# A change to a kernel

A Trainium2 kernel in raw Bass. Each change is traced through the code before it is run; then its result is given, and at the end why.

## The kernel

This version passes the check below. Parts that the changes do not touch are left out, as marked.

~~~python
import math
from contextlib import ExitStack
import concourse.bass as bass
from concourse import mybir
F32 = mybir.dt.float32
BF16 = mybir.dt.bfloat16
I32 = mybir.dt.int32
ALU = mybir.AluOpType
ACT = mybir.ActivationFunctionType
AX = mybir.AxisListType
def flamingo_two_layers(
    nc: bass.Bass,
# ... lines 13 to 24 left out
    g_res: bass.AP,
    g_init: bass.AP,
    w_int8: bass.AP,
    out: bass.AP,
):
    NB, S, C = x.shape
    NP, CC = ctx_2048.shape[1:]
    P = 128
    T = S // P
    KT = C // P
    H = 16
    D = C // H
    HU = H // 2
# ... lines 38 to 43 left out
    KM = KR + 3
    VW = 32
    HG = 4
    NG = H // HG
    HS = NG * NKT * 2
    SR = 3
    PR = 8
    assert HS % SR == 0 and HS % PR == 0 and H * T % HS == 8
    SCALE = D ** -0.5
# ... lines 53 to 64 stand in the diff
    with ExitStack() as ctx:
        def sb(name, shape, dt=F32):
            return ctx.enter_context(nc.sbuf_tensor(name, shape, dt))
        def ps(name, shape, dt=F32):
            return ctx.enter_context(nc.psum_tensor(name, shape, dt))
        def sem(name):
            return ctx.enter_context(nc.semaphore(name))
        xs = sb("xs", [P, NB, T, C])
# ... lines 73 to 75 left out
        onesb = sb("onesb", [P, P], BF16)
        ones2 = sb("ones2", [P, S])
        mhalf = sb("mhalf", [P, NB * T])
        iota_i = sb("iota_i", [P, S], I32)
        iota_s = sb("iota_s", [P, S])
        iota_pi = sb("iota_pi", [P, 1], I32)
        iota_p = sb("iota_p", [P, 1])
# ... lines 83 to 100 left out
        q6 = sb("q6", [P, 4, HU, S], BF16)
        k6 = sb("k6", [P, 4, HU, KEYP], BF16)
        v = sb("v", [P, 2, NKT, H, VW])
# ... lines 104 to 107 left out
        neg = sb("neg", [P, 2, T, HU])
        negp = sb("negp", [P, 2, T, 3, HU], BF16)
        negT = sb("negT", [3 * HU, S], BF16)
# ... lines 111 to 118 left out
        mv1 = sb("mv1", [P, NB * T, 2])
        mx1 = sb("mx1", [P, NB * T])
        mn1 = sb("mn1", [P, NB * T])
        lens_i = sb("lens_i", [NB, NP], I32)
# ... lines 123 to 131 stand in the diff
        st_ps = [ps(f"st_ps{i}", [P, 512]) for i in range(SR)]
        ms_ps = [ps(f"ms_ps{i}", [P, 512]) for i in range(2)]
        pv_ps = ps("pv_ps", [P, 512])
        misc = ps("misc", [P, 512])
        aux = ps("aux", [P, 512])
# ... lines 137 to 140 left out
        st_w0 = stage[:, 10 * C:12 * C].rearrange("p (o c) -> p o c", c=C)
        st_w1 = stage[:, 12 * C:14 * C].rearrange("p (o c) -> p o c", c=C)
        st_tmp = stage[:, 14 * C:16 * C].rearrange("p (o c) -> p o c", c=C)
# ... lines 144 to 149 stand in the diff
        def again(lo, n, shape):
            return stage[:, lo:lo + n].rearrange(shape, t=T, c=C)
        yq = [again(i * T * C, T * C, "p (t c) -> p t c") for i in range(2)]
# ... lines 153 to 163 left out
        m2_ps = [st_ps[2], aux]
        outb = xn
        mvt = sb("mvt", [P, T, 2])
        rs = sb("rs", [P, T])
        rs1 = sb("rs1", [P, NB * T])
        nm1 = sb("nm1", [P, NB * T])
        am1 = sb("am1", [P, NB * T])
        am2 = sb("am2", [P, NB * T])
# ... lines 172 to 177 left out
        d_w = sem("d_w")
        d_x = [sem(f"d_x{i}") for i in range(2)]
        d_cx = [sem(f"d_cx{i}") for i in range(2)]
# ... lines 181 to 186 stand in the diff
        s_set_v = sem("s_set_v")
        s_set_a = sem("s_set_a")
        s_stat0 = sem("s_stat0")
# ... lines 190 to 196 left out
        s_free = [sem("s_mfree"), sem("s_afree")]
        s_ms = sem("s_ms")
        s_red = sem("s_red")
        s_negc = sem("s_negc")
        s_st = sem("s_st")
        s_exp = sem("s_exp")
        s_pv = sem("s_pv")
# ... lines 204 to 210 stand in the diff
        s_cxp = sem("s_cxp")
        s_vcx = sem("s_vcx")
        s_std = sem("s_std")
        s_glob = sem("s_glob")
# ... lines 215 to 239 left out
        def wait(e, semaphore, value):
            if not isinstance(value, int) or value > 0:
                e.wait_ge(semaphore, value)
        def own_wait(e, semaphore, value):
            e.wait_ge(semaphore, value)
            e.sem_inc(s_waits)
        def live(b):
# ... lines 247 to 253 stand in the diff
        LOOP0, LOOP1 = 2, NB - 6
        def job_no(b, name):
            bank, at = JOBS[name][:2]
            mine = [(u, off) for m, u, _, off in JOBS.values() if m == bank]
            if isinstance(b, int):
# ... lines 259 to 261 left out
        def wait_full(e, b, name):
            e.wait_ge(s_full[JOBS[name][0]], job_no(b, name) + 1)
        def wait_taken(e, b, name):
            e.wait_ge(s_free[JOBS[name][0]], job_no(b, name) + 1)
        def own_wait_full(e, b, name):
            own_wait(e, s_full[JOBS[name][0]], job_no(b, name) + 1)
        def own_wait_taken(e, b, name):
            own_wait(e, s_free[JOBS[name][0]], job_no(b, name) + 1)
# ... lines 270 to 273 left out
        def iterations(e, body, setup={}):
            for b in range(FIRST, LOOP0):
                body(b // 2, b % 2)
                if b in setup:
                    setup[b]()
            with e.Fori(LOOP0 // 2, LOOP1 // 2) as i:
                body(i, 0)
# ... lines 281 to 287 stand in the diff
        STACK = 2 * SLOTS * 16
        block = ctx.enter_context(nc.Block())
        def sync_attention(sp):
            sp.dma_start(st_qkv, w_qkv.rearrange("(o p) c -> p o c", p=P)).then_inc(d_w0, 16)
            sp.dma_start(xs[:, 0, :, :], x_rows[0]).then_inc(d_x[0], 16)
            for dst, src in (
                (gates[:, 0:2], g_xattn.partition_broadcast(P)),
                (gates[:, 2:4], g_ffn.partition_broadcast(P)),
                (bias_p[:, :], b_proj.partition_broadcast(P)),
                (bias_0[:, :], b_ternary.partition_broadcast(P)),
                (ginit[:, :], g_init[0:C].partition_broadcast(P)),
            ):
                sp.dma_start(dst, src).then_inc(d_w0, 16)
            sp.dma_start(cx[0:NP, 0, :], ctx_2048[0]).then_inc(d_cx[0], 16)
            sp.dma_start(xs[:, 1, :, :], x_rows[1]).then_inc(d_x[1], 16)
# ... lines 303 to 310 left out
            ):
                sp.dma_start(dst, src).then_inc(d_w, 16)
            for k in range(KT):
                sp.dma_start(gres_c[:, k:k + 1], g_res[k * P:(k + 1) * P].rearrange("(p o) -> p o", o=1)).then_inc(d_w, 16)
            sp.dma_start(cx[0:NP, 1, :], ctx_2048[1]).then_inc(d_cx[1], 16)
            def stack(B, par, m):
                r = 2 * par + m
                U = B * 2 + m
                wait(sp, s_st, (U - 3) * (HS // 2))
                for part, steps in ((0, 1), (1, 3), (2, 4)):
                    sp.wait_ge(s_split, U * 4 + steps)
                    for slot in range(SLOTS):
                        rows = slice(slot * D, slot * D + D)
                        if Q_PART[slot] == part:
                            sp.dma_start(q6[rows, r, :, :], parts[:, m, part, 0:S]).then_inc(d_stack[r], 16)
                        if K_PART[slot] == part:
                            sp.dma_start(k6[rows, r, :, 0:KEYS], parts[:, m, part, S:FC]).then_inc(d_stack[r], 16)
            def body(i, par):
                b, opp = i * 2 + par, 1 - par
                if live(b + 5):
# ... lines 331 to 340 stand in the diff
                    own_wait(sp, s_vcx, b + 2)
                    sp.wait_ge(s_u, (b + 1) * 4 + 3)
                    sp.dma_start(cx[0:NP, opp, :], ctx_2048[b + 3]).then_inc(d_cx[opp], 16)
                if live(b + 2):
                    stack(b + 2, par, 1)
            iterations(sp, body)
        def pool_attention(pool):
            pool.memset(ident[:, :], 0.0).then_inc(s_const, 1)
            pool.memset(identb[:, :], 0.0).then_inc(s_const, 1)
            pool.wait_ge(s_const, 2)
            for m in (ident, identb):
                pool.affine_select(out=m[:, :], in_=m[:, :], compare_op=ALU.not_equal, fill=1.0, base=0,
                                   pattern=[[-1, P]], channel_multiplier=1).then_inc(s_const, 1)
            pool.memset(ones[:, :], 1.0).then_inc(s_const, 1)
            pool.memset(ones2[:, :], 1.0).then_inc(s_const, 1)
            pool.memset(onesb[:, :], 1.0).then_inc(s_const, 1)
            for c, value in enumerate((128.0 - ROUND, -ROUND, -128.0)):
                pool.memset(cst[:, c:c + 1], value).then_inc(s_const, 1)
            pool.memset(mv23[:, :, :, :], 1.0).then_inc(s_const, 1)
            pool.memset(gath[:, :, :], 1.0).then_inc(s_const, 1)
            pool.memset(mhalf[:, :], -0.5).then_inc(s_const, 1)
            pool.iota(iota_i[:, :], pattern=[[1, S]], base=0, channel_multiplier=0).then_inc(s_const, 1)
            pool.iota(iota_pi[:, :], pattern=[[0, 1]], base=0, channel_multiplier=1).then_inc(s_const, 1)
            pool.wait_ge(s_const, 15)
            pool.tensor_copy(iota_s[:, :], iota_i[:, :]).then_inc(s_const, 1)
            pool.tensor_copy(iota_p[:, :], iota_pi[:, :]).then_inc(s_const, 1)
            pool.memset(k6[0:KR, :, :, KEYS:KEYP], 0.0).then_inc(s_const, 1)
            pool.wait_ge(s_const, 18)
            pool.memset(k6_ones[:, KON // 2:], ONES_PAIR).then_inc(s_const, 1)
            pool.wait_ge(s_const, 19)
# ... lines 371 to 379 stand in the diff
                    own_wait(pool, s_csq, B + 1)
                    pool.tensor_scalar(csq[0:NP, 1:2], csq[0:NP, 0:1], 1.0 / CC, RMS_EPS, ALU.mult, ALU.add).then_inc(s_u, 1)
                    pool.wait_ge(s_u, c + 1)
# ... lines 383 to 389 stand in the diff
                if live(b + 3):
                    B = b + 3
                    own_wait(pool, s_stat0, (B + 1) * 4)
                    pool.tensor_scalar(rn0[:, 0, :], mv0[:, :, 1], 1.0, LN_EPS, ALU.mult, ALU.add).then_inc(s_rn0, 1)
# ... lines 394 to 396 left out
                    pool.tensor_tensor(rn0[:, 1, :], rn0[:, 0, :], mhalf[:, 0:T], ALU.pow).then_inc(s_rn0, 1)
                    pool.wait_ge(s_rn0, B * 3 + 2)
                    pool.tensor_tensor(rn0[:, 2, :], rn0[:, 1, :], mv0[:, :, 0], ALU.mult).then_inc(s_rn0, 1)
# ... lines 400 to 410 stand in the diff
                        c = (b + 2) * 8 + m * 4
                        own_wait_taken(pool, b, "q")
                        own_wait_taken(pool, b, "kcT")
                        own_wait_taken(pool, b, "k")
                        if live(b + 1):
                            own_wait(pool, d_stack[2 * opp + m], (i + (par + 1) // 2) * STACK + STACK)
                        pool.tensor_scalar(parts[:, m, 0, :], f, 1.0, 0.0, ALU.mult, ALU.add).then_inc(s_split, 1)
                        own_wait(pool, s_split, c + 1)
                        pool.tensor_tensor(f, f, parts[:, m, 0, :], ALU.subtract).then_inc(s_split, 1)
                        own_wait(pool, s_split, c + 2)
                        pool.tensor_scalar(parts[:, m, 1, :], f, 1.0, 0.0, ALU.mult, ALU.add).then_inc(s_split, 1)
                        own_wait(pool, s_split, c + 3)
                        pool.tensor_tensor(parts[:, m, 2, :], f, parts[:, m, 1, :], ALU.subtract).then_inc(s_split, 1)
            iterations(pool, body)
        def tensor_attention(pe):
            pe.wait_ge(s_const, N_EARLY)
            pe.wait_ge(d_w0, N_W0 * 16)
            for k in range(KT):
                for o in range(3 * C // P):
                    bank, at = (st_ps[k], o) if o < 4 else (st_ps[2], k * 2 + o - 4)
                    mm = pe.transpose(bank[:, at * P:(at + 1) * P], st_qkv[:, o, k * P:(k + 1) * P], ident[:, :])
            mm.then_inc(s_set_pe, 1)
            def setup():
                pe.wait_ge(d_w, N_W * 16)
                for bank, src in ((ms_ps[0], st_proj), (ms_ps[1], st_in), (pv_ps, st_w1)):
                    for k in range(KT):
                        for o in range(C // P):
                            mm = pe.transpose(bank[:, k * C + o * P:k * C + (o + 1) * P], src[:, o, k * P:(k + 1) * P], ident[:, :])
# ... lines 439 to 444 left out
                for o in range(C // P):
                    mm = pe.matmul(ms_ps[0][:, o * P:(o + 1) * P], ones[:, :], st_tmp[:, o, 0:P], start=True, stop=True)
                mm.then_inc(s_set_pe, 1)
                pe.wait_ge(s_set_v, 25)
                for o in range(C // P):
                    for k in range(KT):
                        pe.transpose(pv_ps[:, :].bitcast(BF16)[:, k * C + o * P:k * C + (o + 1) * P],
                                     w0b[:, o, k * P:(k + 1) * P], identb[:, :])
                        mm = pe.transpose(ms_ps[1][:, :].bitcast(BF16)[:, k * C + o * P:k * C + (o + 1) * P],
                                          w1b[:, o, k * P:(k + 1) * P], identb[:, :])
                mm.then_inc(s_set_pe, 1)
                pe.wait_ge(s_set_v, 27)
                pe.wait_ge(s_k6, 1)
                pe.wait_ge(s_const, N_CONST)
            def body(i, par):
                b, opp = i * 2 + par, 1 - par
                def scores_t(u):
# ... lines 462 to 466 left out
                    for j in range(2):
                        h = (g * HG + pair * 2 + j) % HU
                        mm = pe.matmul(st_ps[u % SR][:, j * S:(j + 1) * S], k6[0:KM, r, h, k * P:(k + 1) * P],
                                       q6[0:KM, r, h, :], start=True, stop=True)
                    mm.then_inc(s_st, 1)
                def scores(B, pB, iB, h, t):
                    r = 2 * pB + h // HU
                    if h % HU == 0 and t == 0:
                        pe.wait_ge(d_stack[r], iB * STACK + STACK)
                    wait(pe, s_red, (B * H + h) * T + t - 1)
                    pe.matmul(ms_ps[t][:, 0:KEYS], q6[0:KR, r, h % HU, t * P:(t + 1) * P],
                              k6[0:KR, r, h % HU, 0:KEYS], start=True, stop=True).then_inc(s_ms, 1)
                def attend(B, pB, w):
                    g, k = w // NKT, w % NKT
                    pe.wait_ge(s_exp, B * HS + 2 * w + 2)
                    if k == 0:
# ... lines 483 to 488 stand in the diff
                                       probs[0:rows, (2 * w + j // 2) % PR, j % 2 * S:(j % 2 + 1) * S],
                                       start=(k == 0), stop=(k == NKT - 1), skip_group_check=True)
                    mm.then_inc(s_pv, 1)
                def make(name, part, off):
                    bank, _, parts_of, _ = JOBS[name]
                    if part == 0:
                        wait(pe, s_free[bank], job_no(b, name))
                    x0, x1 = part // KT, part % KT
                    if name == "xT":
                        pe.wait_ge(s_xn, (b + 3) * 2)
                        for t in range(T):
                            for k in range(KT):
                                mm = pe.transpose(misc[:, k * S + t * P:k * S + (t + 1) * P],
                                                  xn[:, par, t, k * P:(k + 1) * P], ident[:, :])
                    elif name in ("q", "k"):
# ... lines 504 to 508 left out
                        mm = pe.matmul(misc[:, x0 * S:(x0 + 1) * S], wqkvT[:, x1, at:at + P], xnT[:, par, x1, :],
                                       start=(x1 == 0), stop=(x1 == KT - 1), skip_group_check=True)
                    elif name == "v":
                        mm = pe.matmul(misc[:, x0 * C:(x0 + 1) * C], xnT[:, opp, x1, x0 * P:(x0 + 1) * P],
                                       wqkvT[:, x1, 2 * C:3 * C], start=(x1 == 0), stop=(x1 == KT - 1), skip_group_check=True)
                    elif name == "proj":
                        if part == 0:
                            wait_taken(pe, b, "aT")
                        mm = pe.matmul(misc[:, x0 * C:(x0 + 1) * C], attnT[:, x1, x0 * P:(x0 + 1) * P],
                                       wprojT[:, x1, :], start=(x1 == 0), stop=(x1 == KT - 1), skip_group_check=True)
                    elif name == "kcT":
                        pe.wait_ge(s_cxp, b + 3)
                        for m in range(2):
                            mm = pe.transpose(aux[:, m * P:m * P + NP], cxp[0:NP, m * P:(m + 1) * P], ident[0:NP, 0:NP])
                    elif name in ("neg0", "neg1"):
                        m = int(name[3])
                        pe.wait_ge(s_negc, ((b + off) * 2 + m) * 4 + 4)
                        for t in range(T):
                            mm = pe.transpose(aux[:, :].bitcast(BF16)[0:3 * HU, t * P:(t + 1) * P],
                                              negp[:, m, t, :, :].rearrange("p a h -> p (a h)"), identb[:, :])
                    elif name[0] == "o":
                        g = int(name[1])
                        pe.wait_ge(s_oT, (b + off) * NG + g + 1)
                        for t in range(T):
                            mm = pe.transpose(aux[:, t * P:(t + 1) * P], oT[:, t * P:(t + 1) * P], ident[:, :])
                    elif name == "aT":
                        wait_taken(pe, b, "o3")
                        for t in range(T):
# ... lines 537 to 545 stand in the diff
                    for nxt, h, t in which:
                        if nxt and live(b + 1):
                            scores(b + 1, opp, i + (par + 1) // 2, h, t)
                        elif not nxt and live(b):
                            scores(b, par, i, h, t)
                for u in range(HS):
# ... lines 552 to 557 left out
                            make(name, u - at, off)
                    if u == 1 and live(b - 1):
                        attend(b - 1, opp, NG * NKT - 1)
# ... lines 561 to 567 stand in the diff
            dve.wait_ge(s_const, N_EARLY)
            dve.wait_ge(s_set_a, 1)
            for vec, gate in ((bias_p, 0), (bias_0, 2)):
                dve.tensor_scalar(vec[:, :], vec[:, :], tg[:, gate:gate + 1], None, ALU.mult).then_inc(s_set_v, 1)
            dve.tensor_scalar(ginit[:, :], ginit[:, :], BCOEF, None, ALU.mult).then_inc(s_set_v, 1)
            def weights_qkv():
                dve.wait_ge(s_set_pe, 1)
                for k in range(KT):
                    for a in range(4):
                        dve.tensor_copy(wqkvT[:, k, a * P:(a + 1) * P].rearrange("p (d h) -> p d h", h=HU),
# ... lines 578 to 580 left out
            def setup():
# ... lines 582 to 584 left out
                dve.tensor_tensor_scan(ends[:, :], ones[0:NB, 0:NP], lens[:, :], -1.0, ALU.mult, ALU.add).then_inc(s_set_v, 1)
                dve.wait_ge(s_set_v, 6)
                dve.tensor_scalar(lens[:, :], ends[:, :], 0.0, float(S), ALU.is_lt, ALU.mult).then_inc(s_set_v, 1)
                dve.wait_ge(s_set_v, 7)
                dve.tensor_tensor(ends[:, :], ends[:, :], lens[:, :], ALU.add).then_inc(s_set_v, 1)
                dve.wait_ge(s_set_pe, 3)
                dve.tensor_copy(wprojT[:, :, :], ms_ps[0][:, :].rearrange("p (k c) -> p k c", c=C)).then_inc(s_set_v, 1)
                for k in range(KT):
                    ins = dve.tensor_scalar(winT[:, k, :], ms_ps[1][:, k * C:(k + 1) * C], gres_c[:, k:k + 1], None, ALU.mult)
                ins.then_inc(s_set_v, 1)
                dve.wait_ge(s_set_pe, 5)
# ... lines 596 to 607 left out
                dve.tensor_scalar(small[:, 6:7], small[:, 1:2], 0.5, None, ALU.mult).then_inc(s_set_v, 1)
                dve.tensor_scalar(small[:, 7:8], small[:, 1:2], -0.5, None, ALU.mult).then_inc(s_set_v, 1)
                for o in range(C // P):
                    ins = dve.tensor_scalar(st_tmp[:, o, 0:P], ident[:, :], small[:, 2 + o:3 + o], None, ALU.mult)
                ins.then_inc(s_set_v, 1)
                for o in range(C // P):
                    ins = dve.tensor_scalar(st_in[:, o, :], w1t[:, o, :], small[:, 4 + o:5 + o], 127.0, ALU.mult, ALU.min)
                ins.then_inc(s_set_v, 1)
                dve.wait_ge(s_set_v, 20)
                dve.tensor_scalar(st_in, st_in, -127.0, ROUND, ALU.max, ALU.add).then_inc(s_set_v, 1)
                dve.wait_ge(s_set_v, 21)
                dve.tensor_scalar(w1b, st_in, -ROUND, None, ALU.add).then_inc(s_set_v, 1)
# ... lines 620 to 622 left out
                dve.tensor_tensor(w0b, st_proj, st_w0, ALU.subtract).then_inc(s_set_v, 1)
                dve.wait_ge(s_set_pe, 7)
                dve.tensor_scalar(w1s[:, :], ms_ps[0][:, 0:C], tg[:, 3:4], None, ALU.mult).then_inc(s_set_v, 1)
                dve.wait_ge(s_set_pe, 8)
                dve.tensor_copy(w0T[:, :, :], pv_ps[:, :].bitcast(BF16)[:, 0:KT * C].rearrange("p (k c) -> p k c", c=C))
                dve.tensor_copy(w1q[:, :, :], ms_ps[1][:, :].bitcast(BF16)[:, 0:KT * C].rearrange("p (k c) -> p k c", c=C)).then_inc(s_set_v, 1)
            def body(i, par):
                b, opp = i * 2 + par, 1 - par
                def maximum(B, h, t):
                    m = h // HU
                    if h % HU == 0 and t == 0 and live(B - 1):
                        dve.wait_ge(s_negc, ((B - 1) * 2 + m) * 4 + 4)
# ... lines 635 to 653 stand in the diff
                    dve.reciprocal(rcp[:, :, :], o4[:, :, :, D]).then_inc(s_rcp, 1)
                    dve.wait_ge(s_rcp, B * NG + g + 1)
                    dve.tensor_tensor(attn[:, :, g * HG * D:(g + 1) * HG * D].rearrange("p t (j d) -> p t j d", d=D),
                                      o4[:, :, :, 0:D], rcp[:, :, :].unsqueeze(3).broadcast_to([P, T, HG, D]),
                                      ALU.mult).then_inc(s_free[1], 1)
                def maxima(which):
                    for nxt, h, t in which:
                        if nxt and live(b + 1):
                            maximum(b + 1, h, t)
                        elif not nxt and live(b):
                            maximum(b, h, t)
                for u in range(HS):
                    first, *others = maxima_of(u)
                    maxima([first])
                    if u == 2 and live(b + 3):
                        dve.wait_ge(d_x[opp], (i + (par + 3) // 2) * 16 + 16)
                        if live(b + 2):
                            own_wait(dve, s_rn0, (b + 3) * 3)
                        for t in range(T):
                            dve.bn_stats(bn[:, t, :], xs[:, b + 3, t, :]).then_inc(s_stat0, 1)
                    if u == 4 and live(b + 3):
                        own_wait(dve, s_stat0, (b + 3) * 4 + 2)
                        for t in range(T):
                            dve.bn_aggr(mv0[:, t, :], bn[:, t, :]).then_inc(s_stat0, 1)
                    if u == 5 and live(b - 1):
# ... lines 679 to 688 stand in the diff
                        dve.scalar_tensor_tensor(xs[:, b - 1, :, :], misc[:, :].rearrange("p (t c) -> p t c", c=C), tg[:, 0:1],
                                                 xs[:, b - 1, :, :], ALU.mult, ALU.add).then_inc(s_free[0], 1)
                    if u == 14 and live(b - 1):
                        own_wait_taken(dve, b, "proj")
# ... lines 693 to 739 stand in the diff
            def setup():
                act.wait_ge(s_set_v, 27)
            def body(i, par):
                b, opp = i * 2 + par, 1 - par
                def exp(u):
                    act.wait_ge(s_st, b * HS + u + 1)
                    wait(act, s_pv, b * (HS // 2) + (u - PR) // 2 + 1)
                    act.activation(probs[:, u % PR, :], st_ps[u % SR][:, :], ACT.Exp).then_inc(s_exp, 1)
                def neg_rows(B, pB, m, waits):
                    wait_full(act, b, f"neg{m}")
                    if waits:
                        act.wait_ge(d_neg[2 * par + 1 - m], i * 16 + 16)
                    act.copy(negT[:, :], aux[:, :].bitcast(BF16)[0:3 * HU, 0:S]).then_inc(s_free[1], 1)
                    own_wait_taken(act, b, f"neg{m}")
                    act.dma_start(q6[KR:KM, 2 * pB + m, :, :], negT[:, :]).then_inc(d_neg[2 * pB + m], 16)
                def copy_o(B, g):
                    act.wait_ge(s_pv, (B * NG + g + 1) * NKT)
                    if not (isinstance(b, int) and B * NG + g == 0):
                        wait_full(act, b - (g == 3), f"o{(g - 1) % NG}")
                    act.copy(oT[:, :], pv_ps[:, 0:S]).then_inc(s_oT, 1)
                for u in range(HS):
                    if u == 1 and live(b + 2):
                        wait_full(act, b, "xT")
                        act.copy(xnT[:, par, :, :], misc[:, :].rearrange("p (k r) -> p k r", r=S)).then_inc(s_free[0], 1)
# ... lines 764 to 772 left out
                    if u == 6 and live(b + 2):
# ... lines 774 to 776 left out
                        act.mul(qk[:, :, 0:S], misc[:, :].rearrange("p (m r) -> p m r", m=2), SCALE).then_inc(s_free[0], 1)
                    if u == 6 and live(b - 1):
                        wait_full(act, b, "aT")
                        act.copy(attnT[:, :, :], aux[:, :].rearrange("p (k r) -> p k r", r=S)).then_inc(s_free[1], 1)
                    if u == 8 and live(b):
                        neg_rows(b, par, 1, True)
                    if u == 10 and live(b + 2):
# ... lines 784 to 786 left out
                        for m in range(2):
                            ins = act.copy(cxp[0:NP, m * P:(m + 1) * P].rearrange("p (d h) -> p d h", h=HU),
                                           cx[0:NP, par, m * P:(m + 1) * P].rearrange("p (h d) -> p d h", d=D))
                        ins.then_inc(s_cxp, 1)
                    if u == 13 and live(b + 3):
# ... lines 792 to 797 left out
                        for t in range(T):
                            act.activation(xn[:, opp, t, :], xs[:, B, t, :], ACT.Identity, bias=rn0[:, 3, t:t + 1],
                                           scale=rn0[:, 1, t:t + 1]).then_inc(s_xn, 1)
# ... lines 801 to 809 stand in the diff
                    if u == 21 and live(b + 1):
                        neg_rows(b + 1, opp, 0, live(b))
                    if u == 19 and live(b + 1):
                        if live(b - 1):
                            act.wait_ge(s_pv, b * (HS // 2))
                        act.wait_ge(d_cx[opp], (i + (par + 1) // 2) * 16 + 16)
                        act.copy(v[0:NP, opp, T, :, 0:D], cx[0:NP, opp, C:CC].rearrange("p (h d) -> p h d", d=D)).then_inc(s_vcx, 1)
                    if u == 23 and live(b + 1):
                        wait_full(act, b, "v")
                        act.wait_ge(s_vcx, b + 2)
                        act.copy(v[:, opp, 0:T, :, 0:D], misc[:, :].rearrange("p (t h d) -> p t h d", t=T, d=D)).then_inc(s_free[0], 1)
                    if live(b):
                        exp(u)
            iterations(act, body, {-2: setup})
# ... lines 824 to 826 left out
        def row_iterations(e, body):
            for n in range(ROW_PEEL):
                body(n // 2, n % 2)
            with e.Fori(ROW_PEEL // 2, NB // 2) as i:
                body(i, 0)
                body(i, 1)
            for n in range(NB, NB + FINAL):
                body(n // 2, n % 2)
        def half(i, par, off):
            return i + (par - off) // 2, (par - off) % 2
# ... lines 837 to 844 stand in the diff
                    B, q = n - LOAD, half(i, par, LOAD)[1]
                    if live(B - 2):
                        own_wait(sp, r_m1, B - 1)
                    sp.dma_start(gath[0:NP, q, :], powers_dram[B]).then_inc(d_in[q], 16)
                    sp.dma_start(u_in[0:NP, q, :], input_dram[B]).then_inc(d_in[q], 16)
                if live(n - FINAL):
                    B, q = n - FINAL, half(i, par, FINAL)[1]
                    sp.wait_ge(r_out, (B + 1) * T)
                    sp.dma_start(out_rows[B], outb[:, q, :, :]).then_inc(d_out[q], 16)
            row_iterations(sp, body)
            for q in d_out:
                sp.wait_ge(q, NB // 2 * 16)
        def pool_rows(pool):
            pool.wait_ge(s_glob, 13)
            def body(i, par):
                n = i * 2 + par
                if live(n - FINAL):
# ... lines 862 to 865 left out
                    for t in range(T):
                        pool.tensor_tensor(outb[:, q, t, :], xs[:, B, t, :], prod[q][:, t, :], ALU.add).then_inc(r_out, 1)
                if live(n - ROUND0):
                    B = n - ROUND0
                    pool.wait_ge(r_y, (B + 1) * T)
                    for t in range(T):
                        pool.tensor_tensor(xs[:, B, t, :], xs[:, B, t, :], bias_0[:, :], ALU.add).then_inc(r_b0, 1)
# ... lines 873 to 891 left out
        def tensor_rows(pe):
# ... lines 893 to 897 left out
            def body(i, par):
                n = i * 2 + par
                def transposes(bank, rows, identity, done):
                    for t in range(T):
                        for k in range(KT):
                            mm = pe.transpose(bank[:, k * S + t * P:k * S + (t + 1) * P], rows[:, t, k * P:(k + 1) * P], identity[:, :])
                    mm.then_inc(done, 1)
                def product(bank, rowsT, w, done):
                    for t in range(T):
                        for k in range(KT):
                            mm = pe.matmul(bank[:, t * C:(t + 1) * C], rowsT[:, k, t * P:(t + 1) * P], w[:, k, :],
# ... lines 909 to 925 left out
                if live(n - MM1):
# ... lines 927 to 930 left out
                    for t in range(T):
# ... lines 932 to 934 left out
                        mm = pe.matmul(m1_ps[q][:, t * C:(t + 1) * C], gath[0:NP + 1, q, t * P:(t + 1) * P],
                                       u_in[0:NP + 1, q, :], start=False, stop=True)
                    mm.then_inc(r_m1, 1)
# ... lines 938 to 943 left out
                if live(n - MM2):
                    B, q = n - MM2, half(i, par, MM2)[1]
                    pe.wait_ge(r_c3, B + 1)
                    wait(pe, r_p, (B - 1) * T)
# ... lines 948 to 957 stand in the diff
            dve.tensor_tensor(am2[:, :], am2[:, :], am1[:, :], ALU.max).then_inc(s_glob, 1)
            dve.wait_ge(s_glob, 4)
            dve.tensor_tensor_reduce(am2[:, :], am2[:, :], rs1[:, :], 1.0, 0.0, ALU.mult, ALU.max, am1[:, 0:1]).then_inc(s_glob, 1)
# ... lines 961 to 963 left out
            dve.tensor_scalar(small[:, 8:9], misc[:, P:P + 1], 1.0 / 127.0, None, ALU.mult).then_inc(s_glob, 1)
            dve.wait_ge(s_glob, 9)
            dve.reciprocal(small[:, 9:10], small[:, 8:9]).then_inc(s_glob, 1)
            dve.scalar_tensor_tensor(small[:, 10:11], small[:, 8:9], small[:, 1:2], tg[:, 2:3], ALU.mult, ALU.mult).then_inc(s_glob, 1)
            dve.wait_ge(s_glob, 11)
            dve.tensor_scalar(am1[:, :], rs1[:, :], small[:, 9:10], None, ALU.mult).then_inc(s_glob, 1)
            dve.wait_ge(s_glob, 12)
            dve.tensor_tensor(nm1[:, :], nm1[:, :], am1[:, :], ALU.mult).then_inc(s_glob, 1)
            def body(i, par):
                n = i * 2 + par
                has_0, has_1, has_q = live(n - UPD0), live(n - UPD1), live(n - QUANT)
                if live(n - SCALED):
# ... lines 976 to 979 left out
                    for t in range(T):
                        dve.scalar_tensor_tensor(prod[q][:, t, :], m2_ps[q][:, t * C:(t + 1) * C], ls3[:, q, t:t + 1],
                                                 w1s[:, :], ALU.mult, ALU.mult).then_inc(r_p, 1)
# ... lines 983 to 1035 left out
        def scalar_rows(act):
            act.wait_ge(s_glob, 13)
            def body(i, par):
# ... lines 1039 to 1067 left out
                if live(n - NORM1):
# ... lines 1069 to 1072 left out
                    for t in range(T):
                        act.activation(yx[q][:, t, :], xs[:, B, t, :], ACT.Identity, bias=rn23[:, 1, 0, t:t + 1],
                                       scale=rn23[:, 0, 0, t:t + 1]).then_inc(r_yx, 1)
                if live(n - NORM3):
# ... lines 1077 to 1080 left out
                    for t in range(T):
                        act.activation(y3[q][:, t, :], xs[:, B, t, :], ACT.Identity, bias=rn23[:, 1, 1, t:t + 1],
                                       scale=rn23[:, 0, 1, t:t + 1]).then_inc(r_y3, 1)
                if live(n):
                    if live(n - 2):
                        act.wait_ge(r_s, n - 1)
                    for t in range(T):
                        c = n * T + t
                        act.activation(yq[par][:, t, :], xs[:, n, t, :], ACT.Identity, bias=nm1[:, bass.ds(c, 1)],
                                       scale=am1[:, bass.ds(c, 1)]).then_inc(r_y, 1)
# ... lines 1091 to 1128 left out
~~~

## The check

Each version is built for the chip and then run in the instruction-level simulator with its race detector on. The run must end, and the outputs must be finite and agree with the reference within bounds. A version can fail by a data race, a semaphore race, a deadlock, NaN or inf, wrong values, a read of memory that it has not written, or a refusal by the build. The simulator fills memory that was never written with NaN and refuses most reads of bytes that still belong to an earlier tile. The race detector takes semaphore waits and drains, with what follows from them, as order. Queue order serves between TensorE's matmuls and transposes, except in the row-tile case below; on another engine it does not order a compute instruction's write after an earlier compute instruction's read, whatever the distance. It also counts as data races, when nothing orders them, two engines on one PSUM bank and 32-partition quadrant, reads included; two matmuls from different row tiles of one tiling mode into one bank and quadrant; and two Pool instructions in which different Q7 cores both read or both write the same 16 partitions, the cores being counted from each operand's start partition. A wait on an engine's compute instruction covers its earlier compute instructions. Most reads of SBUF or PSUM bytes last written under another tensor's name are refused, padding included.

## Change 1, to the kernel above

~~~diff
--- before.py
+++ after.py
@@ -53,12 +53,14 @@
     LN_EPS = 1e-5
     RMS_EPS = 1e-5
     ROUND = 1.5 * 2.0 ** 23
+    FAR = 16.0
     DT = -math.log(-math.expm1(-0.001))
     BCOEF = math.exp(-0.001)
     assert (S, C, T, KT) == (256, 256, 2, 2) and NP <= P and CC == 2 * C
     Q_PART = [0, 0, 1, 1, 0, 2]
     K_PART = [0, 1, 0, 1, 2, 0]
     powers_dram = nc.dram_tensor("powers", (NB, NP, S), F32, kind="Internal").ap()
+    plug_dram = nc.dram_tensor("plugs", (NB, S), F32, kind="Internal").ap()
     input_dram = nc.dram_tensor("recurrence_input", (NB, NP, C), F32, kind="Internal").ap()
     x_rows = x.rearrange("b (t p) c -> b p t c", p=P)
     out_rows = out.rearrange("b (t p) c -> b p t c", p=P)
@@ -123,9 +125,9 @@
         lens = sb("lens", [NB, NP])
         ends = sb("ends", [NB, NP])
         endsT = sb("endsT", [P, NB])
-        endw = sb("endw", [P, NB])
-        hot = sb("hot", [P, S], BF16)
-        plug = sb("plug", [P, 4, S])
+        plug = sb("plug", [P, 2, S])
+        iota_n = sb("iota_n", [P, 1])
+        sel = sb("sel", [P, 2 * NB], BF16)
         gath = sb("gath", [P, 2, S])
         csq = sb("csq", [P, 3])
         u_in = sb("u_in", [P, 2, C])
@@ -144,6 +146,9 @@
         st_b = attn[:, :, :].bitcast(BF16).rearrange("p t c -> p (t c)")
         w0b = st_b[:, 0:2 * C].rearrange("p (o c) -> p o c", c=C)
         w1b = st_b[:, 2 * C:4 * C].rearrange("p (o c) -> p o c", c=C)
+        hots = xs[:, NB - NB // 4:NB, :, :].rearrange("p b t c -> p (b t c)").bitcast(BF16).rearrange("p (b r) -> p b r", r=S)
+        steps = xs[0:NB, NB - NB // 4 - 2, :, :]
+        plugs = xs[0:NB, NB - NB // 4 - 1, 0, :]
         k6_ones = k6[KR:KM, :, :, :].rearrange("p r h k -> p (r h k)").bitcast(F32)
         KON = 4 * HU * KEYP // 2
         ONES_PAIR = 1.0 + 0x3F80 * 2.0 ** -23
@@ -181,6 +186,12 @@
         d_stack = [sem(f"d_stack{i}") for i in range(4)]
         d_neg = [sem(f"d_neg{i}") for i in range(4)]
         d_dep = [sem(f"d_dep{i}") for i in range(2)]
+        d_pow = [sem(f"d_pow{i}") for i in range(2)]
+        d_plug = [sem(f"d_plug{i}") for i in range(2)]
+        d_plugs = sem("d_plugs")
+        s_hots = sem("s_hots")
+        s_plugs = sem("s_plugs")
+        s_dist = sem("s_dist")
         s_const = sem("s_const")
         s_k6 = sem("s_k6")
         s_set_pe = sem("s_set_pe")
@@ -204,7 +215,6 @@
         s_oT = sem("s_oT")
         s_rcp = sem("s_rcp")
         s_x1 = sem("s_x1")
-        s_hot = sem("s_hot")
         s_plug = sem("s_plug")
         s_decay = sem("s_decay")
         s_csq = sem("s_csq")
@@ -247,7 +257,7 @@
             return not isinstance(b, int) or 0 <= b < NB
         JOBS = {
             "xT": (0, 0, 1, 2), "q": (0, 2, 4, 2), "proj": (0, 8, 4, -1), "k": (0, 14, 4, 2), "v": (0, 19, 4, 1),
-            "ends": (1, 2, 1, 1), "o3": (1, 4, 1, -1), "aT": (1, 6, 1, -1), "neg1": (1, 8, 1, 0), "o0": (1, 10, 1, 0),
+            "o3": (1, 4, 1, -1), "aT": (1, 6, 1, -1), "neg1": (1, 8, 1, 0), "o0": (1, 10, 1, 0),
             "kcT": (1, 12, 1, 2), "o1": (1, 16, 1, 0), "neg0": (1, 20, 1, 1), "o2": (1, 22, 1, 0),
         }
         FIRST, LAST = -3, NB
@@ -281,7 +291,7 @@
                 body(i, 1)
             for b in range(LOOP1, LAST + 1):
                 body(b // 2, b % 2)
-        N_CONST = 21
+        N_CONST = 24
         N_EARLY = 17
         N_W0 = 6
         N_W = 9
@@ -331,10 +341,19 @@
                     sp.wait_ge(s_stat0, (b + 4) * 4)
                     sp.dma_start(xs[:, b + 5, :, :], x_rows[b + 5]).then_inc(d_x[opp], 16)
                 if live(b + 1):
-                    own_wait(sp, s_plug, (b + 1) * 5 + 5)
-                    sp.dma_start(powers_dram[b + 1], gath[0:NP, opp, :]).then_inc(d_dep[opp], 16)
                     own_wait(sp, s_u, (b + 1) * 4 + 4)
                     sp.dma_start(input_dram[b + 1], u_in[0:NP, opp, :]).then_inc(d_dep[opp], 16)
+                if isinstance(b, int) and b == 0:
+                    sp.wait_ge(s_plugs, 3)
+                    sp.dma_start(plug_dram, plugs).then_inc(d_plugs, 16)
+                    sp.wait_ge(d_plugs, 16)
+                if live(b):
+                    if live(b - 2):
+                        sp.wait_ge(s_plug, b - 1)
+                    sp.dma_start(plug[0:NP, par, :], plug_dram[b].partition_broadcast(NP)).then_inc(d_plug[par], 16)
+                if live(b - 1):
+                    own_wait(sp, s_decay, b)
+                    sp.dma_start(powers_dram[b - 1], gath[0:NP, opp, :]).then_inc(d_pow[opp], 16)
                 if live(b + 2):
                     stack(b + 2, par, 0)
                 if live(b + 3) and live(b + 1):
@@ -371,9 +390,28 @@
             pool.memset(v[:, :, :, :, D:VW], 0.0).then_inc(s_const, 1)
             pool.wait_ge(s_const, 20)
             pool.memset(v[:, :, :, :, D:D + 1], 1.0).then_inc(s_const, 1)
+            pool.tensor_scalar(iota_n[:, :], iota_p[:, :], -1.0, 0.0, ALU.mult, ALU.add).then_inc(s_const, 1)
+            pool.memset(sel[:, :], 0.0).then_inc(s_const, 1)
+            pool.wait_ge(s_const, 23)
+            pool.memset(sel[:, NB:NB + 1], 1.0).then_inc(s_const, 1)
             pool.wait_ge(s_set_v, 3)
+            def split_neg(B, m, b):
+                f = neg[:, m, :, :]
+                c = (B * 2 + m) * 4
+                own_wait(pool, s_red, (B * H + (m + 1) * HU) * T)
+                if live(B - 1):
+                    own_wait_full(pool, b - 1, "neg1" if m else "neg0")
+                pool.tensor_scalar(negp[:, m, :, 0, :], f, 1.0, 0.0, ALU.mult, ALU.add).then_inc(s_negc, 1)
+                own_wait(pool, s_negc, c + 1)
+                pool.tensor_tensor(f, f, negp[:, m, :, 0, :], ALU.subtract).then_inc(s_negc, 1)
+                own_wait(pool, s_negc, c + 2)
+                pool.tensor_scalar(negp[:, m, :, 1, :], f, 1.0, 0.0, ALU.mult, ALU.add).then_inc(s_negc, 1)
+                own_wait(pool, s_negc, c + 3)
+                pool.tensor_tensor(negp[:, m, :, 2, :], f, negp[:, m, :, 1, :], ALU.subtract).then_inc(s_negc, 1)
             def body(i, par):
                 b, opp = i * 2 + par, 1 - par
+                if live(b):
+                    split_neg(b, 1, b)
                 if live(b + 1):
                     B = b + 1
                     c = B * 4
@@ -383,7 +421,7 @@
                     pool.tensor_tensor(csq[0:NP, 2:3], csq[0:NP, 1:2], mhalf[0:NP, 0:1], ALU.pow).then_inc(s_u, 1)
                     own_wait(pool, s_u, c + 2)
                     if live(b - 1):
-                        own_wait(pool, d_dep[opp], (i + (par - 1) // 2) * 32 + 32)
+                        own_wait(pool, d_dep[opp], (i + (par - 1) // 2) * 16 + 16)
                     pool.tensor_scalar(u_in[0:NP, opp, :], cx[0:NP, opp, 0:C], 0.0, csq[0:NP, 2:3], ALU.add, ALU.mult).then_inc(s_u, 1)
                     pool.wait_ge(s_u, c + 3)
                     pool.tensor_tensor(u_in[0:NP, opp, :], u_in[0:NP, opp, :], ginit[0:NP, :], ALU.mult).then_inc(s_u, 1)
@@ -400,11 +438,17 @@
                     pool.wait_ge(s_xn, B * 2 + 2)
                     for t in range(T):
                         pool.tensor_tensor(xs[:, B, t, :], xs[:, B, t, :], bias_p[:, :], ALU.add).then_inc(s_xb, 1)
+                if live(b):
+                    own_wait(pool, d_plug[par], i * 16 + 16)
+                    pool.tensor_scalar(plug[0:NP, par, :], plug[0:NP, par, :], 0.0, iota_n[0:NP, :], ALU.add, ALU.add).then_inc(s_dist, 1)
                 if live(b - 1):
-                    own_wait(pool, s_x1, (b - 1) * 7 + 4)
+                    own_wait(pool, s_x1, (b - 1) * 6 + 4)
+                    pool.tensor_copy(mv1[:, bass.ds((b - 1) * T, T), :], mvt[:, :, :]).then_inc(s_std, 1)
                     pool.tensor_scalar(rs[:, :], mvt[:, :, 1], 1.0, LN_EPS, ALU.mult, ALU.add).then_inc(s_std, 1)
-                    own_wait(pool, s_std, (b - 1) * 2 + 1)
+                    own_wait(pool, s_std, (b - 1) * 3 + 2)
                     pool.tensor_tensor(rs1[:, bass.ds((b - 1) * T, T)], rs[:, :], mhalf[:, 0:T], ALU.pow).then_inc(s_std, 1)
+                if live(b + 1):
+                    split_neg(b + 1, 0, b)
                 if live(b + 2):
                     for m in range(2):
                         f = qk[:, m, :]
@@ -483,6 +527,8 @@
                         wait(pe, s_oT, B * NG + g)
                     if w == 0:
                         wait_taken(pe, B - 1, "v")
+                        if isinstance(b, int) and B == 0:
+                            pe.wait_ge(s_plugs, 1)
                     rows = P if k < T else NP
                     for j in range(HG):
                         mm = pe.matmul(pv_ps[VW * j:VW * (j + 1), 0:S], v[0:rows, pB, k, HG * g + j, :],
@@ -537,9 +583,6 @@
                             for k in range(KT):
                                 mm = pe.transpose(aux[:, k * S + t * P:k * S + (t + 1) * P],
                                                   attn[:, t, k * P:(k + 1) * P], ident[:, :])
-                    elif name == "ends":
-                        pe.wait_ge(s_hot, b + 2)
-                        mm = pe.matmul(aux[0:NP, 0:S], onesb[0:NP, 0:NP], hot[0:NP, :], start=True, stop=True)
                     if part == parts_of - 1:
                         mm.then_inc(s_full[bank], 1)
                 def all_scores(which):
@@ -561,7 +604,13 @@
                     elif u % 2 and u > 1 and live(b):
                         attend(b, par, (u - 3) // 2)
                     all_scores(others)
-            iterations(pe, body, {-2: setup})
+            def boundaries():
+                pe.wait_ge(s_hots, NB)
+                for j in range(NB):
+                    mm = pe.matmul(pv_ps[0:NB, 0:S], sel[0:NP, NB - j:2 * NB - j], hots[0:NP, j, :],
+                                   start=(j == 0), stop=(j == NB - 1))
+                mm.then_inc(s_set_pe, 1)
+            iterations(pe, body, {-2: setup, -1: boundaries})
         def vector_attention(dve):
             dve.memset(k6_ones[:, 0:KON // 2], ONES_PAIR).then_inc(s_k6, 1)
             dve.wait_ge(d_w0, N_W0 * 16)
@@ -635,19 +684,6 @@
                     dve.wait_ge(s_ms, (B * H + h) * T + t + 1)
                     dve.tensor_reduce(neg[:, m, t, h % HU:h % HU + 1], ms_ps[t][:, 0:KEYS], AX.X, ALU.max,
                                       negate=True).then_inc(s_red, 1)
-                def split_neg(B, m):
-                    f = neg[:, m, :, :]
-                    c = (B * 2 + m) * 4
-                    dve.wait_ge(s_red, (B * H + (m + 1) * HU) * T)
-                    if live(B - 1):
-                        wait_full(dve, b - 1, "neg1" if m else "neg0")
-                    dve.tensor_copy(negp[:, m, :, 0, :], f).then_inc(s_negc, 1)
-                    dve.wait_ge(s_negc, c + 1)
-                    dve.tensor_tensor(f, f, negp[:, m, :, 0, :], ALU.subtract).then_inc(s_negc, 1)
-                    dve.wait_ge(s_negc, c + 2)
-                    dve.tensor_copy(negp[:, m, :, 1, :], f).then_inc(s_negc, 1)
-                    dve.wait_ge(s_negc, c + 3)
-                    dve.tensor_tensor(negp[:, m, :, 2, :], f, negp[:, m, :, 1, :], ALU.subtract).then_inc(s_negc, 1)
                 def normalise(B, g):
                     wait_full(dve, b, f"o{g}")
                     o4 = aux[:, 0:T * P].rearrange("p (t j c) -> p t j c", t=T, c=VW)
@@ -679,10 +715,6 @@
                         normalise(b - 1, 3)
                     if u in (10, 16, 22) and live(b):
                         normalise(b, (u - 10) // 6)
-                    if u == 5 and live(b):
-                        split_neg(b, 1)
-                    if u == 19 and live(b + 1):
-                        split_neg(b + 1, 0)
                     if u == 12 and live(b - 1):
                         wait_full(dve, b, "proj")
                         dve.wait_ge(s_xb, b * 2)
@@ -693,47 +725,34 @@
                         for t in range(T):
                             dve.bn_stats(bn1[:, t, :], xs[:, b - 1, t, :]).then_inc(s_x1, 1)
                     if u == 17 and live(b - 1):
-                        own_wait(dve, s_x1, (b - 1) * 7 + 2)
+                        own_wait(dve, s_x1, (b - 1) * 6 + 2)
                         if live(b - 2):
-                            own_wait(dve, s_std, (b - 1) * 2)
+                            own_wait(dve, s_std, (b - 1) * 3)
                         for t in range(T):
                             dve.bn_aggr(mvt[:, t, :], bn1[:, t, :]).then_inc(s_x1, 1)
                     if u == 21 and live(b - 1):
-                        dve.wait_ge(s_x1, (b - 1) * 7 + 4)
-                        dve.tensor_copy(mv1[:, bass.ds((b - 1) * T, T), :], mvt[:, :, :]).then_inc(s_x1, 1)
                         dve.tensor_reduce(mx1[:, bass.ds((b - 1) * T, T)], xs[:, b - 1, :, :], AX.X, ALU.max).then_inc(s_x1, 1)
                     if u == 23 and live(b - 1):
                         dve.tensor_reduce(mn1[:, bass.ds((b - 1) * T, T)], xs[:, b - 1, :, :], AX.X, ALU.min).then_inc(s_x1, 1)
-                    if u == 1 and live(b + 1):
-                        if live(b):
-                            wait_full(dve, b - 1, "ends")
-                        dve.tensor_scalar(hot[0:NP, :], iota_s[0:NP, :], endsT[0:NP, bass.ds(b + 1, 1)], None,
-                                          ALU.is_equal).then_inc(s_hot, 1)
-                    c = (b + 1) * 5
-                    if u == 3 and live(b + 1):
-                        wait_full(dve, b, "ends")
-                        dve.tensor_scalar(plug[0:NP, 0, :], aux[0:NP, 0:S], 1.0, None, ALU.min).then_inc(s_free[1], 1)
-                    if u == 4 and live(b + 1):
-                        wait_taken(dve, b, "ends")
-                        dve.tensor_tensor_scan(plug[0:NP, 1, :], ones2[0:NP, :], plug[0:NP, 0, :], -1.0, ALU.mult, ALU.add).then_inc(s_plug, 1)
-                    if u == 7 and live(b + 1):
-                        dve.wait_ge(s_plug, c + 1)
-                        dve.tensor_scalar(plug[0:NP, 2, :], plug[0:NP, 1, :], 0.0, float(NP - 1), ALU.max, ALU.min).then_inc(s_plug, 1)
-                    if u == 9 and live(b + 1):
-                        dve.wait_ge(s_plug, c + 2)
-                        if live(b):
-                            dve.wait_ge(s_decay, b + 1)
-                        dve.tensor_scalar(plug[0:NP, 3, :], plug[0:NP, 2, :], iota_p[0:NP, :], 0.0, ALU.subtract, ALU.max).then_inc(s_plug, 1)
-                    if u == 10 and live(b + 1):
-                        if live(b - 1):
-                            dve.wait_ge(d_dep[opp], (i + (par - 1) // 2) * 32 + 32)
-                        dve.tensor_scalar(gath[0:NP, opp, :], plug[0:NP, 2, :], iota_p[0:NP, :], None, ALU.is_ge).then_inc(s_plug, 1)
-                    if u == 15 and live(b + 1):
-                        dve.wait_ge(s_plug, c + 4)
-                        dve.wait_ge(s_decay, b + 2)
-                        dve.tensor_tensor(gath[0:NP, opp, :], gath[0:NP, opp, :], plug[0:NP, 1, :], ALU.mult).then_inc(s_plug, 1)
+                    if u == 20 and live(b):
+                        dve.wait_ge(s_dist, b + 1)
+                        if live(b - 2):
+                            dve.wait_ge(d_pow[par], (i - 1) * 16 + 16)
+                        dve.scalar_tensor_tensor(gath[0:NP, par, :], plug[0:NP, par, :], -FAR, plug[0:NP, par, :],
+                                                 ALU.mult, ALU.max).then_inc(s_plug, 1)
+                    if isinstance(b, int) and b == -1 and u < NB // 2:
+                        for j in range(2 * u, 2 * u + 2):
+                            dve.tensor_scalar(hots[0:NP, j, :], iota_s[0:NP, :], endsT[0:NP, j:j + 1], None,
+                                              ALU.is_equal).then_inc(s_hots, 1)
                     maxima(others)
-            iterations(dve, body, {-3: weights_qkv, -2: setup})
+            def boundaries():
+                dve.wait_ge(s_set_pe, 9)
+                dve.tensor_scalar(steps[:, 0, :], pv_ps[0:NB, 0:S], 1.0, None, ALU.min).then_inc(s_plugs, 1)
+                dve.wait_ge(s_plugs, 1)
+                dve.tensor_tensor_scan(steps[:, 1, :], ones2[0:NB, :], steps[:, 0, :], -1.0, ALU.mult, ALU.add).then_inc(s_plugs, 1)
+                dve.wait_ge(s_plugs, 2)
+                dve.tensor_scalar(plugs, steps[:, 1, :], 0.0, float(NP - 1), ALU.max, ALU.min).then_inc(s_plugs, 1)
+            iterations(dve, body, {-3: weights_qkv, -2: setup, -1: boundaries})
         def scalar_attention(act):
             act.wait_ge(d_w0, N_W0 * 16)
             act.activation(tg[:, :], gates[:, :], ACT.Tanh).then_inc(s_set_a, 1)
@@ -801,9 +820,9 @@
                     if u == 15 and live(b + 2):
                         wait_full(act, b, "kcT")
                         act.copy(qk[:, :, 2 * S:FC], aux[:, 0:2 * P].rearrange("p (m r) -> p m r", m=2)[:, :, 0:NP]).then_inc(s_free[1], 1)
-                    if u == 11 and live(b + 1):
-                        act.wait_ge(s_plug, (b + 1) * 5 + 3)
-                        act.activation(plug[0:NP, 1, :], plug[0:NP, 3, :], ACT.Exp, scale=-DT).then_inc(s_decay, 1)
+                    if u == 11 and live(b - 1):
+                        act.wait_ge(s_plug, b)
+                        act.activation(gath[0:NP, opp, :], gath[0:NP, opp, :], ACT.Exp, scale=-DT).then_inc(s_decay, 1)
                     if u == 18 and live(b + 2):
                         wait_full(act, b, "k")
                         act.copy(qk[:, :, S:2 * S], misc[:, :].rearrange("p (m r) -> p m r", m=2)).then_inc(s_free[0], 1)
@@ -837,8 +856,8 @@
         tq_ps = ms_ps[0][:, :].bitcast(BF16)
         t3_ps = ms_ps[1][:, :].bitcast(BF16)
         def sync_rows(sp):
-            for q in d_dep:
-                sp.wait_ge(q, NB // 2 * 32)
+            for q in d_dep + d_pow:
+                sp.wait_ge(q, NB // 2 * 16)
             def body(i, par):
                 n = i * 2 + par
                 if live(n - LOAD):
@@ -948,10 +967,10 @@
                     product(m2_ps[q], q3T, w1q, r_m2)
             row_iterations(pe, body)
         def vector_rows(dve):
-            dve.wait_ge(s_x1, NB * 7)
+            dve.wait_ge(s_x1, NB * 6)
+            dve.wait_ge(s_std, NB * 3)
             dve.tensor_scalar(nm1[:, :], mv1[:, :, 0], -1.0, None, ALU.mult).then_inc(s_glob, 1)
             dve.wait_ge(s_glob, 1)
-            dve.wait_ge(s_std, NB * 2)
             dve.tensor_tensor(am1[:, :], mx1[:, :], nm1[:, :], ALU.add).then_inc(s_glob, 1)
             dve.scalar_tensor_tensor(am2[:, :], mn1[:, :], -1.0, nm1[:, :], ALU.mult, ALU.subtract).then_inc(s_glob, 1)
             dve.wait_ge(s_glob, 3)
~~~

### Trace

1. Hunks in order.
 - FAR = 16.0; new DRAM `plug_dram` (NB, S).
 - SBUF: `endw`, `hot` and two slots of `plug` go; `iota_n` [P,1] and `sel` [P,2NB] bf16 come. Views `hots`, `steps`, `plugs` lie in late rows of `xs`.
 - Semaphores: `d_pow`×2, `d_plug`×2, `d_plugs`, `s_hots`, `s_plugs`, `s_dist` added; `s_hot` removed. Job "ends" leaves bank `aux`. N_CONST becomes 24.
 - SP: `u_in` keeps `d_dep`; one DMA `plugs`→`plug_dram`, a broadcast per batch into `plug`, and `powers` from `gath` a batch later.
 - Pool: `iota_n`, `sel`, `split_neg`, the `plug` distance, the `mv1` copy.
 - PE: `boundaries` into `pv_ps`, wait on `s_plugs`.
 - DVE: `split_neg` and old plug steps go; `hots`, `boundaries`, one `scalar_tensor_tensor` come; `s_x1` is 6 per batch and `s_std` 3.
 - ACT: Exp in place on `gath`. The row phase has new totals.

2. Constants. `s_const` runs 17 after the two iota copies, 18 and 19 for k6, 20 and 21 for v, 22 `iota_n`, 23 `sel` zero, 24 the one column. `pool.wait_ge(s_const, 23)` stands between the two `sel` writes and also covers `iota_n`. `iota_p` (17) was covered by the wait for 18 before `iota_n` reads it. PE waits N_CONST = 24 at the end of `setup`, before `boundaries`. Closed.

3. Views. `hots` spans NB/4 rows of 512 fp32, which is NB/4·1024 bf16, or NB rows of 256. The bytes keep the name xs. Does an x load destroy them? Row r is loaded at SP trip r−5. NB's value is not printed. With NB = 16, `steps` is row 10 (trip 5), `plugs` row 11 (trip 6), `hots` rows 12..15 (trips 7..10). NB = 8 would load `steps` row 4 at trip −1, but LOOP1 = NB−6 = 2 would then leave the dynamic loop empty, so that size is unlikely. `u < NB // 2` with 24 slots covers NB up to 48. The load waits `s_stat0 >= (b+4)*4`, a DVE instruction of trip b, after DVE passed `s_set_pe >= 9`; this orders it after both the PE reads and the DVE reads. `plugs` is read by a DMA that SP awaits with `d_plugs` 16 in trip 0.

4. Boundary matmul. Slice `sel[0:NP, NB-j:2*NB-j]` has its one at column j, so output row j is the column sum of `hots[j]`. For j = 0 the slice ends at 2NB, in range. The accumulation starts once and stays in one bank. Was `pv_ps` still being read? PE waited `s_set_v` 27 after DVE's copies of it. The next writer, `attend` with w = 0 and B = 0, waits `s_plugs` 1 in the peeled trip 0, where b is an int. `s_set_pe` was 8, so 9 is this group. No bank conflict.
 DVE then does min, waits 1, scan, waits 2, clamp. Partitions 0:NB match on both sides.

5. Does `boundaries` deadlock? DVE after trip −1 waits for PE after trip −1. PE in trip −1 needs `neg0` at u=20, from Pool `split_neg(0, 0, -1)`, which needs `s_red` 16 from DVE trip −1. Pool before it needs `s_csq` 1, `s_stat0` 12 and `s_xn` 6, all from trip −1. None needs trip 0. SP waits `s_plugs` 3 only in trip 0. Closed.

6. Values. Before: max(plug−p, 0), Exp, times (plug ≥ p). Now d = plug−p and max(−16d, d). For d ≥ 0 it is d. For d = −1 it is 16; DT ≈ 6.908 gives exp(−110.5), about 1e-48, zero in fp32. d = 0 gives 1. Same matrix. The scan sees the same ones per batch.

7. `plug` ring, trip b. SP waits `s_plug >= b-1` (batch b−2 consumed), DMA into slot par; Pool waits `d_plug[par] >= i*16+16`: b=0 gives 16, b=2 gives 32, b=NB−1 gives NB/2·16. Pool adds `iota_n` in place (immediate, then pointer scalar, the form `u_in` uses) and raises `s_dist`; DVE waits b+1. The next DMA on this semaphore needs `s_plug` b+1, hence after Pool's wait. Closed.

8. `gath` ring. DVE in trip b writes slot par after `d_pow[par] >= (i-1)*16+16`: b=2, i=1 asks 16, the DMA of batch 0 issued in SP trip 1. ACT in trip b+1 waits `s_plug` b+1 and rewrites the slot; SP waits `s_decay` b+1 there and stores. Trip NB stores batch NB−1, since LAST = NB. Totals per parity are NB/2·16 for both `d_dep` and `d_pow`, as `sync_rows` asks. The Pool wait on `d_dep[opp]` for batch b−1: b=1 asks 16, b=2 asks 16 on the odd one. Correct. Row NP of `gath` stays 1.

9. `split_neg` on Pool. Order of `s_negc`: batch b m=1 at the start of trip b, batch b+1 m=0 late in it; 8 per batch and monotone. Reuse of `negp`: m=1 in trip b waits job `neg1` of b−1, m=0 waits `neg0` of b−1, which is batch b. Each internal read is after a wait. DVE's `maximum` waits `s_negc` of the previous batch before rewriting `neg`; it is now a cross-engine wait and the semaphore still serves. All operands start at partition 0, so core shares match.

10. Does the new Pool order close a cycle? In trip b Pool waits: `s_red` (DVE, by u=5), `s_csq`, `s_stat0` (DVE u=4), `s_xn` (ACT u=13), `d_plug` (SP after `s_u`, which Pool raised earlier), `s_x1` (DVE u=17), `s_red` (by u=19), then q, kcT, k taken (ACT u=18). PE's `neg1` at u=8 needs the first split only. `neg0` at u=20 needs DVE through u=19. DVE at u=20 needs `s_dist`, before Pool's `s_x1` wait. ACT at u=11 needs `s_plug` from trip b−1. SP reaches the broadcast after DVE u=4 and after Pool's `s_u`; its `s_decay` wait comes later and precedes stack(b+2), needed next trip. Pool's trip b−1 tail needs stacks of batch b, issued in SP trip b−2. No cycle. The list `maxima_of` is left out; the old DVE sites at u=5 and u=19 show the maxima were done there.

11. Removed waits. `dve.wait_ge(s_x1, (b-1)*7+4)` at u=21 also ordered `bn_aggr` of bn1 before the next `bn_stats` write. DVE queue order does not order a write after a read, so who does now? `normalise(b, 2)` at u=22 waits on `s_rcp`, raised by a DVE instruction after u=17, and that covers `bn_aggr`; in trip b+1, `normalise(b, 3)` at u=5 does the same. Closed before u=14.
 `mvt`: Pool waits `s_x1 >= (b-1)*6+4`, copies and computes; DVE's next `bn_aggr` waits `s_std >= (b-1)*3`, the full previous batch, which also orders Pool's reuse of `rs`. The pow waits +2, covering the `rs` write. `vector_rows` waits `s_std` NB·3 before reading `mv1`.

12. Removing "ends". `job_no` derives from `JOBS`, and its remaining lines are left out. Every `aux` job still waits `s_free[1]` and each keeps one taker, so increments stay serial. The `attn` writes are still behind `wait_full` on "o" jobs, which follow "aT" in PE order.

13. Space shrinks by about 2.5 KiB; semaphores grow by 7, and the Trainium skill gives 256 per core. Dynamic `plug_dram[b].partition_broadcast` pairs two forms used separately before; nothing printed forbids it.

14. Weighing. No fault was found. The riskiest new accesses are scratch in `xs` (closed by `s_stat0` behind `s_set_pe` 9) and the lost bn1 ordering (closed by `s_rcp`). Remaining doubt is NB and the elided lines. The forecast is a pass.

Verdict before the run: it passes the check (chance of passing: 82 in 100).

### Result

The version passed the check. It also gave the right result on a Trainium2 chip.

## Why change 1 passed

A near version failed with a data race:

~~~text
RaceCondition: Single-core race (core 0)
READ(mv1) without proper synchronization with prior op WRITE(mv1) which is Pool instruction #955, but this READ is only synchronized with Pool instructions through #954.
Prior Instruction I-2048 :  PL TensorCopy out=[dt.float32@mv1_set+124:[[128, 128], [1, 4]]] in=[dt.float32@mvt_set:[[4, 128], [1, 4]]]  update:S[s_std]++1
[cut]
~~~

From that version to this one:

~~~diff
--- before.py
+++ after.py
@@ -969,7 +969,7 @@
         def vector_rows(dve):
             dve.wait_ge(s_x1, NB * 6)
+            dve.wait_ge(s_std, NB * 3)
             dve.tensor_scalar(nm1[:, :], mv1[:, :, 0], -1.0, None, ALU.mult).then_inc(s_glob, 1)
             dve.wait_ge(s_glob, 1)
-            dve.wait_ge(s_std, NB * 3)
             dve.tensor_tensor(am1[:, :], mx1[:, :], nm1[:, :], ALU.add).then_inc(s_glob, 1)
             dve.scalar_tensor_tensor(am2[:, :], mn1[:, :], -1.0, nm1[:, :], ALU.mult, ALU.subtract).then_inc(s_glob, 1)
~~~

The easiest place to break was the new owner of `mv1`. Before the change, DVE wrote it and counted the write in `s_x1`. Now Pool runs `pool.tensor_copy(mv1[...], mvt[...])` and counts it in `s_std`. DVE reads `mv1[:, :, 0]`, the means of all batches, at the start of `vector_rows`.

`dve.wait_ge(s_x1, NB * 6)` covers only DVE work: two `bn_stats`, two `bn_aggr` and two reductions per batch. What keeps the read right is `dve.wait_ge(s_std, NB * 3)` placed above the `nm1` instruction.

The near version had that wait one instruction later. The message names a READ of `mv1` against the Pool copy at offset 124, length 4. Each batch fills T·2 = 4 values, so this is batch 31, the last, which fits NB = 32. DVE's last earlier wait on the semaphore, `own_wait(dve, s_std, (b - 1) * 3)` in trip 32, asks 93, while the last copy raises it to 94. This likely explains why the read was ordered only through Pool #954 and not #955. The moved wait asks 96.

The deciding rule, that another engine's write needs a semaphore wait before the read, comes from the check and the message. The near version on a chip: not run.

The trace in hindsight. The forecast was right. Step 11 decided it: "`vector_rows` waits `s_std` NB·3 before reading `mv1`", which is the line that separates the two versions. Step 14 did not rank this access among the riskiest. Step 3 tried NB = 16 because NB is not printed. The message's offset fits NB = 32, which puts `steps` in row 22, `plugs` in row 23 and `hots` in rows 24 to 31, so its ordering argument stands. Step 10 rested on the left-out `maxima_of`, and step 12 on the left-out lines of `job_no`; the pass settles both for this schedule. It also settles step 13's doubt about `plug_dram[b].partition_broadcast(NP)`. The right result on the chip was measured, not inferred from the simulator.

To carry over. When a write moves to another engine and another semaphore, find each later reader, the first one after the loop included, and check that a wait on the new semaphore, or one from which it follows, stands above that read and reaches the count of the batch it reads, after the loop the last batch's count.
